# A change to a kernel

A Trainium2 kernel in raw Bass. Each change is traced through the code before it is run; then its result is given, and at the end why.

## The inputs

From the reference program:

~~~python
kernel_name = 'mk_recurrent_d2_jaxref_r4_41cfc6'
~~~

The reference program's inputs, by name, type and shape:

~~~text
L0_attn_x: float32 [4, 1024, 256]
L0_attn_qkv_w: float32 [256, 768]
L0_attn_qkv_b: float32 [768]
L0_attn_proj_w: float32 [256, 256]
L0_attn_proj_b: float32 [256]
L0_attn_rel_bias: float32 [127, 16]
L0_ffn_w_router: float32 [256, 32]
L0_ffn_w_gate: float32 [32, 256, 256]
L0_ffn_w_up: float32 [32, 256, 256]
L0_ffn_w_down: float32 [32, 256, 256]
L1_attn_Wq: float32 [256, 256]
L1_attn_bq: float32 [256]
L1_attn_Wk: float32 [256, 256]
L1_attn_bk: float32 [256]
L1_attn_Wv: float32 [256, 256]
L1_attn_bv: float32 [256]
L1_ffn_Wg: float32 [256, 8]
L1_ffn_bg: float32 [8]
L1_ffn_W1: float32 [8, 256, 1024]
L1_ffn_b1: float32 [8, 1024]
L1_ffn_W2: float32 [8, 1024, 256]
L1_ffn_b2: float32 [8, 256]
~~~

## The kernel

This version passes the check below. Parts that the changes do not touch are left out, as marked.

~~~python
import numpy as np
import concourse.bass as bass
from concourse import mybir
F32 = mybir.dt.float32
I32 = mybir.dt.int32
ALU = mybir.AluOpType
ACT = mybir.ActivationFunctionType
AX = mybir.AxisListType
P = 128
BATCH, SEQ, D = 4, 1024, 256
T = BATCH * SEQ
NT = T // P
KD = D // P
LN_EPS = 1e-5
HEADS, WIN = 16, 64
HD = D // HEADS
PAIRS = HEADS // 2
E0, F0 = 32, 256
CAP = -(-5 * T // (4 * E0))
SLOTS0 = E0 * CAP
E1, F1, TOPK = 8, 1024, 2
PAIR_SLOTS, SINGLE_SLOTS, PAIRS_BEFORE = T * TOPK // (2 * P), E1, 18
SLOT_TILES = [2] * PAIRS_BEFORE + [1] * SINGLE_SLOTS + [2] * (PAIR_SLOTS - PAIRS_BEFORE)
SLOT_AT = [*range(0, 2 * PAIRS_BEFORE, 2), *range(2 * PAIR_SLOTS, 2 * PAIR_SLOTS + SINGLE_SLOTS),
           *range(2 * PAIRS_BEFORE, 2 * PAIR_SLOTS, 2)]
NSLOT = len(SLOT_TILES)
TILES1 = sum(SLOT_TILES)
SLOTS1 = TILES1 * P
assert PAIRS_BEFORE % 2 == 0 and (T * TOPK + E1 * (P - 1)) // P <= TILES1
KF1, WEXP = F1 // P, KD * F1 + F1 // P * D + F1 // P + D
UNIT_EPS, TOPK_EPS = 1e-8, 1e-8
CONST_COLS = {}
def constants():
    p = np.arange(P)
    parts = [
# ... lines 36 to 40 left out
        ("iota0", np.tile(np.arange(E0), (P, 1))),
        ("iota0_low", np.tile(np.arange(E0) - E0, (P, 1))),
        ("iota1_low", np.tile(np.arange(E1) - E1, (P, 1))),
        ("token", (np.arange(NT) * P)[None, :] + p[:, None] + 1),
        ("row_no", np.tile(np.arange(P), (P, 1))),
        ("row_aside", T + 1 + np.arange(TILES1)[None, :] % 2 * P + p[:, None]),
        ("slot_start", np.tile(np.array(SLOT_AT) * P, (P, 1))),
    ]
    at = 0
# ... lines 50 to 63 left out
CONSTS = constants()
class Waits:
    def __init__(self, engine):
        self.engine, self.seen = engine, {}
    def wait_ge(self, sem, value):
        if self.seen.get(sem, 0) < value:
            self.engine.wait_ge(sem, value)
            self.seen[sem] = value
class Count:
    def __init__(self):
        self.n = 0
    def step(self):
        self.n += 1
        return 1
class Use:
    def __init__(self, bank, before, filled, emptied):
        self.bank, self.before, self.filled, self.emptied = bank, before, filled, emptied
class Banks:
    def __init__(self):
        self.fills, self.frees, self.use = [0] * 8, [0] * 8, {}
    def take(self, item, bank, frees=1):
        before = self.frees[bank]
        self.fills[bank] += 1
        self.frees[bank] += frees
        self.use[item] = Use(bank, before, self.fills[bank], self.frees[bank])
GT = 4 * CAP // P
GROUP = 4
UNITS, UW, UT, SR, PR0, STEPS = NT // 2, 4, 2 * P, 2, 3, 2 * NT
FIRST_TILES = 7
RR, TILES0, ROWS_AT_ONCE = 4, SLOTS0 // P, 8
FIRST_EXPERT_STEP = 8
POOL_STEPS = [*range(9), *range(50, STEPS)]
QUARTERS = NT // 4
def schedule0(banks):
    plan, turns = [], {"misc": 0, "gu": 0}
    def bank_of(kind):
        turns[kind] += 1
        return {"misc": (2, 3), "gu": (4, 5)}[kind][turns[kind] % 2]
    def add(what, *at):
        item = (what, *at)
        plan.append(item)
        if what in ("q", "v", "pturn", "oturn", "proj", "rows", "down"):
            banks.take(item, bank_of("misc"))
        elif what == "k":
            banks.take(item, bank_of("misc"), 2)
        elif what == "gu":
            banks.take(item, bank_of("gu"))
        elif what == "score":
            banks.take(item, at[0] % 2)
        elif what == "pv":
            banks.take((*item, 0), 6)
            banks.take((*item, 1), 7)
        elif what == "turn":
            layer, g = at
            for t in range(g, g + 8, 2):
                banks.take(("turn", layer, t // 2), (4, 5)[(t // 2) % 2])
        elif what == "logits0" and at[0] in (8, 24):
            banks.take(("logits0", at[0] // 16), 6 + at[0] // 16)
        elif what == "route0_count":
            for i in range(2):
                banks.take(("before0", i), 4 + i)
                banks.take(("total0", i), 6 + i)
        elif what == "route0_sum":
            banks.take(item, 4)
        elif what == "fold":
            for n in range(3):
                for c in range(KD):
                    banks.take(("wf", n, c), c)
            banks.take(("bf",), 2)
        elif what == "route1":
            banks.take(item, 4)
    def routing():
        for what in ("best", "hot", "count", "put", "rows", "sum", "known", "get", "gate"):
            add(f"route0_{what}")
            yield
# ... lines 139 to 191 left out
    def advance(generator, n=1):
        return [next(generator, generator) for _ in range(n)][-1] is generator
    route, ffn, combine = routing(), experts(), combination()
    def turned(g):
        add("turn", 0, g)
        add("logits0", g)
# ... lines 198 to 230 left out
    for _ in combine:
        pass
    return plan
CH = 2 * P
CHUNKS, PER_BATCH = T // CH, SEQ // CH
QQ, KK, VV = 0, 1, 2
HR, FIRST_H_BANK = 3, 2
WR = 3
XR = 3
YR = 6
ROW_GROUPS = [(k, t) for t in range(0, NT, ROWS_AT_ONCE) for k in range(TOPK)]
DX = D + E1
XS_AT = PAIRS_BEFORE + SINGLE_SLOTS
IN_ORDER = NSLOT - 8
PASS_AT_ONCE = 2
STORE_AT = IN_ORDER + QUARTERS // PASS_AT_ONCE + 1
FR, SR1, PR1 = 6, 3, 3
NO_ROW = 2 * T
def schedule1(banks):
    plan, turns = [], {"spectra": 0}
    def add(what, *at):
        item = (what, *at)
        plan.append(item)
        if what == "spectra":
            for n in (KK, VV, QQ):
                turns["spectra"] += 1
                banks.take(("spectra", at[0], n), turns["spectra"] % 2)
        elif what == "nyq_count":
            banks.take(("nyq_upto",), 2)
            banks.take(("nyq_total",), 3)
        elif what == "route1_count":
            banks.take(("before1",), 4)
            banks.take(("total1",), 5)
        elif what == "nyq_turn":
            banks.take(item, 6)
        elif what in ("rows_of", "inverse"):
            banks.take(item, 7)
        elif what == "xg_turn":
            banks.take(item, 6)
        elif what == "w1":
            if at[0] == 0:
                for c in range(HR):
                    banks.take((*item, c), FIRST_H_BANK + c)
        elif what == "w2":
            banks.take(item, 5)
# ... lines 276 to 286 left out
    for n in range(WR):
        add("load_weights", n)
    add("rows_of")
    for n in range(2):
        add("load_rows1", n)
    add("nyq_turn")
    add("spectra", 2)
    add("bind", 0)
    add("magnitudes", 1)
    add("route1_rest")
    add("xg_turn", 0)
    unstored = list(range(IN_ORDER, NSLOT))
    for n in range(NSLOT):
        ch = n + 1
        if n + 2 < NSLOT:
            add("load_rows1", n + 2)
        if n >= IN_ORDER:
            for q in range(QUARTERS)[PASS_AT_ONCE * (n - IN_ORDER):][:PASS_AT_ONCE]:
                add("load_pass", q)
        add("w1", n)
        if n + 1 < NSLOT:
            add("xg_turn", n + 1)
        passing = range(QUARTERS)[PASS_AT_ONCE * (n - 1 - IN_ORDER):][:PASS_AT_ONCE] if n > IN_ORDER else ()
        if n > IN_ORDER:
            add("final", n - 1)
        for q in passing:
            add("pass", q)
        if ch + 2 < CHUNKS:
            add("spectra", ch + 2)
        if ch < CHUNKS:
# ... lines 317 to 319 left out
            add("magnitudes", ch + 1)
        if ch - 1 < CHUNKS:
            add("inverse", ch - 1)
        for q in passing:
            add("store_pass", q)
        add("y1_out", n)
        if IN_ORDER <= n + 1 < NSLOT:
            add("load_sums", n + 1)
        if n + WR < NSLOT:
            add("load_weights", n + WR)
        if XS_AT <= n < XS_AT + QUARTERS:
            add("load_xs", n - XS_AT)
        if n >= STORE_AT:
            for _ in range(2):
                add("store_final", unstored.pop(0))
    for n in unstored[:-1]:
        add("store_final", n)
    add("final", NSLOT - 1)
    add("store_final", NSLOT - 1)
    add("last")
    return plan
def build(nc, a, out):
    top, SBUF_END = [16512], 229344
    def place(name, shape, dtype=F32):
        size = 4
        for n in shape[1:]:
            size *= n
        t = nc.alloc_sbuf_tensor_at(name, list(shape), dtype, offset=top[0])
        top[0] += -(-size // 32) * 32
        assert top[0] <= SBUF_END, (name, top[0])
        return t
    def dram(name, shape):
        return nc.dram_tensor(name, shape, F32, kind="Internal").ap()
    signal = nc.alloc_semaphore
    PS = nc.alloc_psum_tensor("PS", [P, 8, 512], F32)
# ... lines 355 to 359 left out
    free = [signal(f"bank{b}_free") for b in range(8)]
    xn0_dram, result0 = dram("xn0_dram", (T, D)), dram("result0", (SLOTS0, D))
    xn0_view = xn0_dram.rearrange("(t p) d -> p t d", p=P)
    xn_dram, sums = dram("xn_dram", (T, DX)), dram("sums", (T + 2 * P, D))
    wf_dram = dram("wf_dram", (P, 3 * KD * (D + 1)))
    xs_dram = dram("xs_dram", (T, 2 * D))
    x_view = a["x"].rearrange("(t p) d -> p t d", p=P)
    xs_view = xs_dram.rearrange("(t p) (h d) -> p h t d", p=P, h=2)
    x1_view = xs_view[:, 0, :, :]
    xn_view = xn_dram.rearrange("(t p) d -> p t d", p=P)
    out_view = out.rearrange("(t p) d -> p t d", p=P)
    sums_view = sums[0:T, :].rearrange("(t p) d -> p t d", p=P)
    const = place("const", [P, CONSTS[0].shape[1]])
    C = {n: const[:, lo:hi] for n, (lo, hi) in CONST_COLS.items()}
    ident = C["ident"]
# ... lines 375 to 377 left out
    token_of = place("token_of", [P, TILES1], I32)
    sum_to = place("sum_to", [P, TILES1], I32)
# ... lines 380 to 385 left out
    NB = D + 1
    RN = E1 + 3
# ... lines 388 to 394 left out
    X = place("X", [P, NT, D])
    xn_base = top[0]
    XN = place("XN", [P, NT, D])
    after_xn = top[0]
    XT = place("XT", [P, NT // 2, KD, 2 * P])
    s_base = top[0]
    S = place("S", [P, NT, D])
# ... lines 402 to 429 left out
    KB = place("KB", [P, KD, UW, 4, WIN])
    VW = 2 * HD + 1
    VB = place("VB", [P, 2, 2, PAIRS, 2, VW])
# ... lines 433 to 436 left out
    PT = place("PT", [P, 2, KD, 4, P])
    after_pt = top[0]
    inv_sum = place("inv_sum", [P, KD, 4, 2])
    O = place("O", [P, 2, PAIRS, HD])
    OT = place("OT", [P, 2, P])
# ... lines 442 to 487 left out
    slot_f = place("slot_f", [P, TOPK, NT])
    slot1 = place("slot1", [P, TOPK, NT], I32)
    weight1 = place("weight1", [P, TOPK, NT])
    number1 = place("number1", [P, TOPK, NT])
    turn_of = tmp1[:, 0:2 * TOPK * NT // E1, :].rearrange("p (a k n) e -> p a k (n e)", a=2, k=TOPK)
    weight_of = place("weight_of", [P, 2, NT, E1])
    tile_i = place("tile_i", [P, TOPK, NT], I32)
    tile_f = place("tile_f", [P, TOPK, NT])
    in_tile = place("in_tile", [P, TOPK, NT])
# ... lines 497 to 501 left out
    row_token = place("row_token", [P, TILES1])
# ... lines 503 to 515 left out
    Z = place("Z", [P, 3, 3, 2, CH])
    SQ = place("SQ", [P, 2, 3, 2, CH])
    MAG = place("MAG", [P, 3, 3, CH])
    PR = place("PR", [P, 2, 4, CH])
    RUN = place("RUN", [P, 2, 2, CH])
    U = place("U", [P, 2, 2, CH])
    s1 = place("s1", [P, 2, 2, D])
    KF = KF1
    top[0] = persistent_top
    WE = place("WE", [P, WR, WEXP])
# ... lines 526 to 528 left out
    b1 = [WE[:, i, KD * F1 + KF * D:KD * F1 + KF * D + KF] for i in range(WR)]
    b2 = [WE[:, i, WEXP - D:WEXP] for i in range(WR)]
    top[0] = persistent_top + -(-4 * WR * WEXP // 32) * 32
    xg = place("xg", [P, XR, 2, DX])
    xgT = place("xgT", [P, 2, KD, 2 * P])
    chosen = place("chosen", [P, NSLOT, E1])
    part_w = place("part_w", [P, 2, 2, E1])
    slot_w = place("slot_w", [P, 2, 2])
    assert top[0] <= after_xn
    top[0] = s_base
    hT = place("hT", [P, 2, KF, 2 * P])
    y1 = place("y1", [P, YR, 2, D])
    so_far = place("so_far", [P, 2, 2, D])
    assert top[0] <= work
    top[0] = after_xn
    xs = [place(f"xs{q}", [P, 2, 4, D]) for q in range(QUARTERS // 2)]
    assert top[0] <= s_base
    top[0] = work
    xs += [place(f"xs{q}", [P, 2, 4, D]) for q in range(QUARTERS // 2, QUARTERS)]
    sums_of = place("sums_of", [P, PR1, 4, D])
    gate_of = place("gate_of", [P, 4, D])
    xs_of = place("xs_of", [P, SR1, 2, 2 * D])
    fin = place("fin", [P, FR, 2, D])
    const_in = signal("const_in")
    x_in = [signal(f"x{q}_in") for q in range(QUARTERS)]
# ... lines 554 to 560 left out
    route, count_ready, reset_ready = signal("route"), signal("count_ready"), signal("reset_ready")
# ... lines 562 to 579 left out
    x1_saved, xn_saved = signal("x1_saved"), signal("xn_saved")
    def wait_layer0_end(w):
        u = use["proj", NT - 1]
        w.wait_ge(free[u.bank], u.emptied)
        for i in range(2):
            w.wait_ge(y0_out[i], 16 * E0)
# ... lines 586 to 589 left out
    centered1, exp1_ready, hot1_ready, slot1_ready = signal("centered1"), signal("exp1_ready"), signal("hot1_ready"), signal("slot1_ready")
# ... lines 591 to 595 left out
    rows_cut, hot_tile_found, hot_tile_ready = signal("rows_cut"), signal("hot_tile_found"), signal("hot_tile_ready")
    hot_row_ready, hot_used = signal("hot_row_ready"), signal("hot_used")
    row_step, rows_ready, number_step = signal("row_step"), signal("rows_ready"), signal("number_step")
    we_in = [signal(f"weights{i}_in") for i in range(WR)]
    xg_in = [signal(f"xg{i}_in") for i in range(XR)]
    y1_out = signal("y1_out")
    sums_zeroed, weights_saved = signal("sums_zeroed"), signal("weights_saved")
    weight_step, chosen_ready, slot_w_step, y_biased, y_summed = (signal("weight_step"), signal("chosen_ready"),
                                                                  signal("slot_w_step"), signal("y_biased"), signal("y_summed"))
    so_far_in = [signal(f"so_far{i}_in") for i in range(2)]
    gated_pass, gate_step, pass_ready, pass_stored = (signal("gated_pass"), signal("gate_step"), signal("pass_ready"),
                                                      signal("pass_stored"))
    xs_of_in = [signal(f"xs_of{i}_in") for i in range(SR1)]
    gated_fin, fin_step, fin_ready = signal("gated_fin"), signal("fin_step"), signal("fin_ready")
    stored = [signal(f"stored{i}") for i in range(2)]
    def wait_x_free(w):
        w.wait_ge(x1_saved, 16 * QUARTERS)
        w.wait_ge(xn_saved, 16 * (NT // 8))
        last = use["turn", 1, NT // 2 - 1]
        w.wait_ge(full[last.bank], last.filled)
    def wait_rows_known(w):
        w.wait_ge(rows_ready, 3)
        w.wait_ge(weights_saved, 16)
        w.wait_ge(chosen_ready, 1)
    def wait_attn1_end(w):
        for i in range(2):
            w.wait_ge(s1_saved[i], 16 * (CHUNKS // 2))
        w.wait_ge(ran, 2 * CHUNKS)
        w.wait_ge(summed, 2 * CHUNKS)
    def wait_sums(w, n):
        w.wait_ge(y1_out, 16 * sum(SLOT_TILES[:n + 1]))
    def tensor(e):
        w = Waits(e)
        def fill_from(u):
            w.wait_ge(free[u.bank], u.before)
        def emptied(item):
            w.wait_ge(free[use[item].bank], use[item].emptied)
        def turn(layer, g):
            w.wait_ge(const_in, 16)
            for pair in range(g // 2, g // 2 + 4):
                u = use["turn", layer, pair]
                fill_from(u)
                out_v = PS[:, u.bank, :].rearrange("p (k n) -> p k n", k=KD)
                for k in range(KD):
                    for j in range(2):
                        w.wait_ge(ln_xn, NT * layer + 2 * pair + j + 1)
                        m = e.transpose(out_v[:, k, j * P:(j + 1) * P], XN[:, 2 * pair + j, k * P:(k + 1) * P], ident)
                m.then_inc(full[u.bank], 1)
# ... lines 644 to 819 left out
        for what, *at in plan1:
# ... lines 821 to 875 left out
            elif what == "xg_turn":
# ... lines 877 to 880 left out
                out_v = PS[:, u.bank, :].rearrange("p (k n) -> p k n", k=KD)
                for j in range(SLOT_TILES[n]):
                    for k in range(KD):
                        m = e.transpose(out_v[:, k, j * P:(j + 1) * P], xg[:, n % XR, j, k * P:(k + 1) * P], ident)
                m.then_inc(full[u.bank], 1)
            elif what == "w1":
                n, = at
# ... lines 888 to 910 left out
    def vector(e):
        w = Waits(e)
        step, nyq_n, inv_n, bind_n = Count(), Count(), Count(), Count()
        def filled_by(u):
            w.wait_ge(full[u.bank], u.filled)
# ... lines 916 to 941 left out
        def over_experts(v, n_e):
            return v.unsqueeze(2).to_broadcast([P, NT, n_e])
        def over_tiles(v, n_e):
            return v.unsqueeze(1).to_broadcast([P, NT, n_e])
        def routed():
            w.wait_ge(route, step.n)
        def first_best(scores, best, iota_low, n_e, tmp, hot, first):
            routed()
            e.tensor_tensor(tmp, scores, over_experts(best, n_e), ALU.is_equal).then_inc(route, step.step())
            routed()
            e.scalar_tensor_tensor(out=tmp, in0=tmp, scalar=-float(n_e), in1=over_tiles(iota_low, n_e), op0=ALU.mult,
                                   op1=ALU.add).then_inc(route, step.step())
            routed()
            e.tensor_reduce(first, tmp, AX.X, ALU.min).then_inc(route, step.step())
            routed()
            e.tensor_scalar(first, first, float(n_e), None, ALU.add).then_inc(route, step.step())
            routed()
            return e.tensor_tensor(hot, over_tiles(iota_low, n_e), over_experts(first, n_e), ALU.is_equal)
        def make_reset(reset):
            e.memset(reset, 1.0).then_inc(route, step.step())
            routed()
            e.memset(reset[:, :, 0:1], 0.0).then_inc(reset_ready, 1)
# ... lines 964 to 986 left out
        for what, *at in plan0:
# ... lines 988 to 1151 left out
            elif what == "proj":
                t, = at
                u = use["proj", t]
                filled_by(u)
                w.wait_ge(sums_zeroed, 16)
                if t >= FIRST_TILES:
                    w.wait_ge(gate_ready, 1)
                    w.wait_ge(rows0_known, 1)
# ... lines 1160 to 1199 left out
        def nyq_done():
            w.wait_ge(nyq_step, nyq_n.n)
        def inv_done():
            w.wait_ge(inv_step, inv_n.n)
        for what, *at in plan1:
# ... lines 1205 to 1274 left out
            elif what == "route1_slots":
# ... lines 1276 to 1319 left out
                    e.tensor_reduce(slot_f[:, k, :], tmp1[:, :, :], AX.X, ALU.add).then_inc(route, step.step())
                routed()
                e.tensor_copy(slot1[:, :, :], slot_f[:, :, :]).then_inc(slot1_ready, 1)
                for i, (least, shift) in enumerate(((PAIRS_BEFORE * 2 * P, SINGLE_SLOTS * P),
                                                    (PAIR_SLOTS * 2 * P, -(PAIR_SLOTS - PAIRS_BEFORE) * 2 * P - SINGLE_SLOTS * P))):
                    e.tensor_scalar(turn_of[:, i, :, :], slot_f[:, :, :], float(least), float(shift), ALU.is_ge,
                                    ALU.mult).then_inc(number_step, 1)
                w.wait_ge(number_step, 2)
                e.tensor_tensor(turn_of[:, 0, :, :], turn_of[:, 0, :, :], turn_of[:, 1, :, :], ALU.add).then_inc(number_step, 1)
                w.wait_ge(number_step, 3)
                e.tensor_tensor(turn_of[:, 0, :, :], turn_of[:, 0, :, :], slot_f[:, :, :], ALU.add).then_inc(number_step, 1)
                w.wait_ge(number_step, 4)
                for k in range(TOPK):
                    e.tensor_tensor(number1[:, k, :], turn_of[:, 0, k, :], turn_of[:, 0, 1 - k, :], ALU.is_gt).then_inc(
                        number_step, 1)
                w.wait_ge(slot1_ready, 1)
                e.tensor_scalar(tile_i[:, :, :], slot1[:, :, :], P.bit_length() - 1, None, ALU.logical_shift_right).then_inc(
                    route, step.step())
                routed()
                e.tensor_copy(tile_f[:, :, :], tile_i[:, :, :]).then_inc(route, step.step())
                routed()
                e.scalar_tensor_tensor(out=in_tile[:, :, :], in0=tile_f[:, :, :], scalar=-float(P), in1=slot_f[:, :, :],
                                       op0=ALU.mult, op1=ALU.add).then_inc(rows_cut, 1)
                w.wait_ge(number_step, 4 + TOPK)
                e.scalar_tensor_tensor(out=number1[:, :, :], in0=number1[:, :, :], scalar=float(T),
                                       in1=C["token"].unsqueeze(1).to_broadcast([P, TOPK, NT]), op0=ALU.mult,
                                       op1=ALU.add).then_inc(rows_cut, 1)
# ... lines 1347 to 1370 left out
            elif what == "rows_of":
# ... lines 1372 to 1396 left out
                e.tensor_tensor(row_empty[:, :], row_empty[:, :], C["row_aside"], ALU.mult).then_inc(row_step, 1)
                e.tensor_scalar(row_later[:, :], row_later[:, :], -float(NO_ROW), float(NO_ROW), ALU.mult,
                                ALU.add).then_inc(row_step, 1)
                e.tensor_scalar(row_v[:, :], row_token[:, :], 0.0, None, ALU.max).then_inc(row_step, 1)
                w.wait_ge(row_step, 7)
                e.tensor_copy(token_of[:, :], row_v[:, :]).then_inc(rows_ready, 1)
                e.tensor_tensor(row_to[:, 0, :], row_empty[:, :], row_token[:, :], ALU.add).then_inc(row_step, 1)
                e.tensor_tensor(row_to[:, 1, :], row_later[:, :], row_v[:, :], ALU.add).then_inc(row_step, 1)
                w.wait_ge(row_step, 9)
                e.tensor_copy(sum_to[:, :], row_to[:, 0, :]).then_inc(rows_ready, 1)
                e.tensor_copy(out_to[:, :], row_to[:, 1, :]).then_inc(rows_ready, 1)
            elif what == "route1_weights":
# ... lines 1409 to 1475 left out
            elif what == "w2":
# ... lines 1477 to 1479 left out
                w.wait_ge(chosen_ready, 1)
                if n >= 2:
                    w.wait_ge(y_summed, sum(SLOT_TILES[:n - 1]))
                e.tensor_tensor(part_w[:, i, 0:tiles, :], xg[:, n % XR, 0:tiles, D:DX],
                                chosen[:, n, :].unsqueeze(1).to_broadcast([P, tiles, E1]), ALU.mult).then_inc(slot_w_step, 1)
                w.wait_ge(slot_w_step, 2 * n + 1)
                e.tensor_reduce(slot_w[:, i, 0:tiles], part_w[:, i, 0:tiles, :], AX.X, ALU.add).then_inc(slot_w_step, 1)
# ... lines 1487 to 1497 left out
                for j in range(tiles):
                    if n < IN_ORDER:
                        e.tensor_scalar(y1[:, n % YR, j, :], y1[:, n % YR, j, :], slot_w[:, i, j:j + 1], None,
                                        ALU.mult).then_inc(y_summed, 1)
                    else:
                        w.wait_ge(so_far_in[i], 16 * sum(SLOT_TILES[IN_ORDER + (n - IN_ORDER) % 2:n + 1:2]))
                        e.scalar_tensor_tensor(out=y1[:, n % YR, j, :], in0=y1[:, n % YR, j, :],
                                               scalar=slot_w[:, i, j:j + 1], in1=so_far[:, i, j, :], op0=ALU.mult,
                                               op1=ALU.add).then_inc(y_summed, 1)
            elif what == "pass":
                q, = at
# ... lines 1509 to 1531 left out
    def scalar(e):
        w = Waits(e)
        def filled_by(u):
            w.wait_ge(full[u.bank], u.filled)
# ... lines 1536 to 1673 left out
        for what, *at in plan1:
# ... lines 1675 to 1738 left out
            elif what == "final":
                n, = at
                i, nth = n % FR, n - IN_ORDER
                w.wait_ge(y_summed, sum(SLOT_TILES[:n + 1]))
                if n - FR >= IN_ORDER:
                    w.wait_ge(stored[n % 2], 16 * sum(SLOT_TILES[IN_ORDER + n % 2:n - FR + 1:2]))
                e.activation(fin[:, i, 0:SLOT_TILES[n], :], y1[:, n % YR, 0:SLOT_TILES[n], :], ACT.Tanh, bias=0.0,
                             scale=0.5).then_inc(gated_fin, 1)
    def gpsimd(e):
        w = Waits(e)
        def load_rows0(n):
            w.wait_ge(rows0_known, 1)
            w.wait_ge(xn0_saved, 16 * (NT // 8))
            w.wait_ge(ln_xn, NT)
            if n >= RR:
                u = use["rows", n - RR]
                w.wait_ge(full[u.bank], u.filled)
            e.indirect_dma_start(
                out=rows0[:, n % RR, :], out_offset=None, in_=xn0_dram,
                in_offset=bass.IndirectOffsetOnAxis(ap=token0_of[:, n:n + 1], axis=0), bounds_check=T - 1,
                oob_is_err=False).then_inc(rows_in[n % RR], 16)
        e.memset(S[:, 0, :], 0.0).then_inc(filled, 1)
        w.wait_ge(filled, 1)
        w.wait_ge(x_in[-1], 16)
        e.dma_start(sums.rearrange("(p r) d -> p r d", p=P),
                    S[:, 0:1, :].to_broadcast([P, NT + 2, D])).then_inc(sums_zeroed, 16)
        e.memset(KB[:, :, :, :, :], 0.0).then_inc(filled, 1)
        e.memset(VB[:, :, :, :, :, :], 0.0).then_inc(filled, 1)
        w.wait_ge(filled, 3)
# ... lines 1768 to 1813 left out
        for what, *at in plan1:
# ... lines 1815 to 1831 left out
            elif what == "load_rows1":
                n, = at
                w.wait_ge(rows_ready, 1)
                if n < XR:
                    wait_x_free(w)
                    w.wait_ge(weights_saved, 16)
                else:
                    last = use["xg_turn", n - XR]
                    w.wait_ge(full[last.bank], last.filled)
                    w.wait_ge(slot_w_step, 2 * (n - XR) + 1)
                for j in range(SLOT_TILES[n]):
                    tile = SLOT_AT[n] + j
                    e.indirect_dma_start(
                        out=xg[:, n % XR, j, :], out_offset=None, in_=xn_dram,
                        in_offset=bass.IndirectOffsetOnAxis(ap=token_of[:, tile:tile + 1], axis=0), bounds_check=T - 1,
                        oob_is_err=False).then_inc(xg_in[n % XR], 16)
            elif what == "y1_out":
                n, = at
                w.wait_ge(rows_ready, 3)
                w.wait_ge(y_summed, sum(SLOT_TILES[:n + 1]))
                if n == 0:
                    w.wait_ge(sums_zeroed, 16)
                elif n < IN_ORDER:
                    wait_sums(w, n - 1)
                else:
                    for q in range(min(PASS_AT_ONCE * (n + 1 - IN_ORDER), QUARTERS)):
                        w.wait_ge(x_in[q], 80)
                for j in range(SLOT_TILES[n]):
                    tile = SLOT_AT[n] + j
                    e.indirect_dma_start(
                        out=sums, out_offset=bass.IndirectOffsetOnAxis(ap=sum_to[:, tile:tile + 1], axis=0),
                        in_=y1[:, n % YR, j, :], in_offset=None, bounds_check=T + 2 * P - 1, oob_is_err=True,
                        compute_op=ALU.add if n < IN_ORDER else ALU.bypass).then_inc(y1_out, 16)
            elif what == "load_sums":
                n, = at
                w.wait_ge(rows_ready, 1)
                wait_sums(w, n - 1)
                w.wait_ge(y_summed, sum(SLOT_TILES[:n - 1]))
                for j in range(SLOT_TILES[n]):
                    tile = SLOT_AT[n] + j
                    e.indirect_dma_start(
                        out=so_far[:, n % 2, j, :], out_offset=None, in_=sums[0:T, :],
                        in_offset=bass.IndirectOffsetOnAxis(ap=token_of[:, tile:tile + 1], axis=0), bounds_check=T - 1,
                        oob_is_err=False).then_inc(so_far_in[n % 2], 16)
                if n >= IN_ORDER:
                    r = n % SR1
                    wait_attn1_end(w)
                    w.wait_ge(x1_saved, 16 * QUARTERS)
                    if n - SR1 >= IN_ORDER:
                        w.wait_ge(fin_ready, n - SR1 - IN_ORDER + 1)
                    for j in range(SLOT_TILES[n]):
                        tile = SLOT_AT[n] + j
                        e.indirect_dma_start(
                            out=xs_of[:, r, j, :], out_offset=None, in_=xs_dram,
                            in_offset=bass.IndirectOffsetOnAxis(ap=token_of[:, tile:tile + 1], axis=0), bounds_check=T - 1,
                            oob_is_err=False).then_inc(xs_of_in[r], 16)
            elif what == "store_final":
                n, = at
                i = n % FR
# ... lines 1891 to 1893 left out
                for j in range(SLOT_TILES[n]):
                    tile = SLOT_AT[n] + j
                    e.indirect_dma_start(
                        out=out, out_offset=bass.IndirectOffsetOnAxis(ap=out_to[:, tile:tile + 1], axis=0),
                        in_=fin[:, i, j, :], in_offset=None, bounds_check=T - 1, oob_is_err=False).then_inc(stored[n % 2], 16)
            elif what == "last":
                for i in range(2):
                    w.wait_ge(stored[i], 16 * sum(SLOT_TILES[IN_ORDER + i::2]))
    def sync(e):
        w = Waits(e)
        def load_gate_up(ex):
            if ex >= 2:
                u = use["gu", ex - 2, 1]
                w.wait_ge(full[u.bank], u.filled)
            for n, name in enumerate(("w_gate", "w_up")):
                e.dma_start(wgt0[:, ex % 2, n, :, :], a[name][ex].rearrange("(k p) n -> p k n", p=P)).then_inc(gu_in[ex % 2], 16)
        def load_down(ex):
            if ex >= 2:
                u = use["down", ex - 2]
                w.wait_ge(full[u.bank], u.filled)
            e.dma_start(wgt0[:, ex % 2, 2, :, :], a["w_down"][ex].rearrange("(k p) n -> p k n", p=P)).then_inc(dn_in[ex % 2], 16)
# ... lines 1915 to 1960 left out
                q, = at
                w.wait_ge(x1_ready, q + 1)
                e.dma_start(x1_view[:, 4 * q:4 * q + 4, :], X[:, 4 * q:4 * q + 4, :]).then_inc(x1_saved, 16)
        def load_xs(q):
            four = slice(4 * q, 4 * q + 4)
            for half in range(2):
                e.dma_start(xs[q][:, half, :, :], xs_view[:, half, four, :]).then_inc(x_in[q], 16)
        for what, *at in plan1:
            if what == "layer1_first":
                u = use["v", UNITS - 1]
# ... lines 1971 to 2024 left out
def kernel(**inputs):
# ... lines 2026 to 2051 left out
    for name, v in data.items():
        arrays[f"in_{name}"] = np.ascontiguousarray(v)
        a[name] = nc.dram_tensor(f"in_{name}", v.shape, mybir.dt.from_np(v.dtype), kind="ExternalInput").ap()
    out = nc.dram_tensor("out", (T, D), F32, kind="ExternalOutput").ap()
# ... lines 2056 to 2059 left out
~~~

## The check

Each version is built for the chip and then run in the instruction-level simulator with its race detector on. The run must end, and the outputs must be finite and agree with the reference within bounds. A version can fail by a data race, a semaphore race, a deadlock, NaN or inf, wrong values, a read of memory that it has not written, or a refusal by the build. The simulator fills memory that was never written with NaN and refuses most reads of bytes that still belong to an earlier tile. The race detector takes semaphore waits and drains, with what follows from them, as order. Queue order serves between TensorE's matmuls and transposes, except in the row-tile case below; on another engine it does not order a compute instruction's write after an earlier compute instruction's read, whatever the distance. It also counts as data races, when nothing orders them, two engines on one PSUM bank and 32-partition quadrant, reads included; two matmuls from different row tiles of one tiling mode into one bank and quadrant; and two Pool instructions in which different Q7 cores both read or both write the same 16 partitions, the cores being counted from each operand's start partition. A wait on an engine's compute instruction covers its earlier compute instructions. Most reads of SBUF or PSUM bytes last written under another tensor's name are refused, padding included.

## Change 1, to the kernel above

~~~diff
--- before.py
+++ after.py
@@ -20,9 +20,10 @@
 SLOTS0 = E0 * CAP
 E1, F1, TOPK = 8, 1024, 2
 PAIR_SLOTS, SINGLE_SLOTS, PAIRS_BEFORE = T * TOPK // (2 * P), E1, 18
-SLOT_TILES = [2] * PAIRS_BEFORE + [1] * SINGLE_SLOTS + [2] * (PAIR_SLOTS - PAIRS_BEFORE)
-SLOT_AT = [*range(0, 2 * PAIRS_BEFORE, 2), *range(2 * PAIR_SLOTS, 2 * PAIR_SLOTS + SINGLE_SLOTS),
-           *range(2 * PAIRS_BEFORE, 2 * PAIR_SLOTS, 2)]
+MIXED = range(PAIRS_BEFORE, PAIRS_BEFORE + SINGLE_SLOTS)
+SLOT_TILES = [2] * PAIRS_BEFORE + [1, 2] * SINGLE_SLOTS + [2] * (PAIR_SLOTS - MIXED.stop)
+SLOT_AT = [*range(0, 2 * MIXED.start, 2), *[at for n in MIXED for at in (2 * PAIR_SLOTS + n - MIXED.start, 2 * n)],
+           *range(2 * MIXED.stop, 2 * PAIR_SLOTS, 2)]
 NSLOT = len(SLOT_TILES)
 TILES1 = sum(SLOT_TILES)
 SLOTS1 = TILES1 * P
@@ -43,7 +44,7 @@
         ("iota1_low", np.tile(np.arange(E1) - E1, (P, 1))),
         ("token", (np.arange(NT) * P)[None, :] + p[:, None] + 1),
         ("row_no", np.tile(np.arange(P), (P, 1))),
-        ("row_aside", T + 1 + np.arange(TILES1)[None, :] % 2 * P + p[:, None]),
+        ("row_aside", 3 * T + 1 + np.arange(TILES1)[None, :] % 2 * P + p[:, None]),
         ("slot_start", np.tile(np.array(SLOT_AT) * P, (P, 1))),
     ]
     at = 0
@@ -236,15 +237,14 @@
 QQ, KK, VV = 0, 1, 2
 HR, FIRST_H_BANK = 3, 2
 WR = 3
-XR = 3
+XR = 4
 YR = 6
 ROW_GROUPS = [(k, t) for t in range(0, NT, ROWS_AT_ONCE) for k in range(TOPK)]
 DX = D + E1
-XS_AT = PAIRS_BEFORE + SINGLE_SLOTS
-IN_ORDER = NSLOT - 8
+XS_AT = PAIRS_BEFORE
+IN_ORDER = NSLOT - 6
 PASS_AT_ONCE = 2
-STORE_AT = IN_ORDER + QUARTERS // PASS_AT_ONCE + 1
-FR, SR1, PR1 = 6, 3, 3
+FR, SR1, PR1 = 5, 2, 3
 NO_ROW = 2 * T
 def schedule1(banks):
     plan, turns = [], {"spectra": 0}
@@ -287,7 +287,7 @@
     for n in range(WR):
         add("load_weights", n)
     add("rows_of")
-    for n in range(2):
+    for n in range(XR - 1):
         add("load_rows1", n)
     add("nyq_turn")
     add("spectra", 2)
@@ -295,22 +295,21 @@
     add("magnitudes", 1)
     add("route1_rest")
     add("xg_turn", 0)
-    unstored = list(range(IN_ORDER, NSLOT))
+    def passes(n):
+        return range(QUARTERS)[PASS_AT_ONCE * (n - IN_ORDER):][:PASS_AT_ONCE] if n >= IN_ORDER else ()
     for n in range(NSLOT):
         ch = n + 1
-        if n + 2 < NSLOT:
-            add("load_rows1", n + 2)
-        if n >= IN_ORDER:
-            for q in range(QUARTERS)[PASS_AT_ONCE * (n - IN_ORDER):][:PASS_AT_ONCE]:
-                add("load_pass", q)
+        if n + XR - 1 < NSLOT:
+            add("load_rows1", n + XR - 1)
+        for q in passes(n):
+            add("load_pass", q)
+        for q in passes(n - 1):
+            add("pass", q)
         add("w1", n)
         if n + 1 < NSLOT:
             add("xg_turn", n + 1)
-        passing = range(QUARTERS)[PASS_AT_ONCE * (n - 1 - IN_ORDER):][:PASS_AT_ONCE] if n > IN_ORDER else ()
         if n > IN_ORDER:
             add("final", n - 1)
-        for q in passing:
-            add("pass", q)
         if ch + 2 < CHUNKS:
             add("spectra", ch + 2)
         if ch < CHUNKS:
@@ -320,19 +319,17 @@
             add("magnitudes", ch + 1)
         if ch - 1 < CHUNKS:
             add("inverse", ch - 1)
-        for q in passing:
-            add("store_pass", q)
-        add("y1_out", n)
+        if n + 1 < NSLOT:
+            add("y1_out", n)
         if IN_ORDER <= n + 1 < NSLOT:
             add("load_sums", n + 1)
+        for q in passes(n - 1):
+            add("store_pass", q)
         if n + WR < NSLOT:
             add("load_weights", n + WR)
-        if XS_AT <= n < XS_AT + QUARTERS:
-            add("load_xs", n - XS_AT)
-        if n >= STORE_AT:
-            for _ in range(2):
-                add("store_final", unstored.pop(0))
-    for n in unstored[:-1]:
+        if XS_AT <= n < XS_AT + 2 * QUARTERS and n < IN_ORDER:
+            add("load_xs", *divmod(n - XS_AT, 2))
+    for n in range(IN_ORDER, NSLOT - 1):
         add("store_final", n)
     add("final", NSLOT - 1)
     add("store_final", NSLOT - 1)
@@ -360,15 +357,15 @@
     free = [signal(f"bank{b}_free") for b in range(8)]
     xn0_dram, result0 = dram("xn0_dram", (T, D)), dram("result0", (SLOTS0, D))
     xn0_view = xn0_dram.rearrange("(t p) d -> p t d", p=P)
-    xn_dram, sums = dram("xn_dram", (T, DX)), dram("sums", (T + 2 * P, D))
+    xn_dram, table = dram("xn_dram", (T, DX)), dram("table", (3 * T + 2 * P, D))
     wf_dram = dram("wf_dram", (P, 3 * KD * (D + 1)))
-    xs_dram = dram("xs_dram", (T, 2 * D))
+    of_token = table[0:3 * T, :].rearrange("(t h) d -> t (h d)", h=3)
     x_view = a["x"].rearrange("(t p) d -> p t d", p=P)
-    xs_view = xs_dram.rearrange("(t p) (h d) -> p h t d", p=P, h=2)
+    xs_view = table[0:3 * T, :].rearrange("(t p h) d -> p h t d", p=P, h=3)
     x1_view = xs_view[:, 0, :, :]
     xn_view = xn_dram.rearrange("(t p) d -> p t d", p=P)
     out_view = out.rearrange("(t p) d -> p t d", p=P)
-    sums_view = sums[0:T, :].rearrange("(t p) d -> p t d", p=P)
+    sums_view = xs_view[:, 2, :, :]
     const = place("const", [P, CONSTS[0].shape[1]])
     C = {n: const[:, lo:hi] for n, (lo, hi) in CONST_COLS.items()}
     ident = C["ident"]
@@ -529,7 +526,7 @@
     b1 = [WE[:, i, KD * F1 + KF * D:KD * F1 + KF * D + KF] for i in range(WR)]
     b2 = [WE[:, i, WEXP - D:WEXP] for i in range(WR)]
     top[0] = persistent_top + -(-4 * WR * WEXP // 32) * 32
-    xg = place("xg", [P, XR, 2, DX])
+    xg = [place(f"xg{i}", [P, 2, DX]) for i in range(XR - 1)]
     xgT = place("xgT", [P, 2, KD, 2 * P])
     chosen = place("chosen", [P, NSLOT, E1])
     part_w = place("part_w", [P, 2, 2, E1])
@@ -538,7 +535,7 @@
     top[0] = s_base
     hT = place("hT", [P, 2, KF, 2 * P])
     y1 = place("y1", [P, YR, 2, D])
-    so_far = place("so_far", [P, 2, 2, D])
+    xg.append(place(f"xg{XR - 1}", [P, 2, DX]))
     assert top[0] <= work
     top[0] = after_xn
     xs = [place(f"xs{q}", [P, 2, 4, D]) for q in range(QUARTERS // 2)]
@@ -547,7 +544,7 @@
     xs += [place(f"xs{q}", [P, 2, 4, D]) for q in range(QUARTERS // 2, QUARTERS)]
     sums_of = place("sums_of", [P, PR1, 4, D])
     gate_of = place("gate_of", [P, 4, D])
-    xs_of = place("xs_of", [P, SR1, 2, 2 * D])
+    xs_of = place("xs_of", [P, SR1, 2, 3 * D])
     fin = place("fin", [P, FR, 2, D])
     const_in = signal("const_in")
     x_in = [signal(f"x{q}_in") for q in range(QUARTERS)]
@@ -602,7 +599,6 @@
     sums_zeroed, weights_saved = signal("sums_zeroed"), signal("weights_saved")
     weight_step, chosen_ready, slot_w_step, y_biased, y_summed = (signal("weight_step"), signal("chosen_ready"),
                                                                   signal("slot_w_step"), signal("y_biased"), signal("y_summed"))
-    so_far_in = [signal(f"so_far{i}_in") for i in range(2)]
     gated_pass, gate_step, pass_ready, pass_stored = (signal("gated_pass"), signal("gate_step"), signal("pass_ready"),
                                                       signal("pass_stored"))
     xs_of_in = [signal(f"xs_of{i}_in") for i in range(SR1)]
@@ -881,7 +877,7 @@
                 out_v = PS[:, u.bank, :].rearrange("p (k n) -> p k n", k=KD)
                 for j in range(SLOT_TILES[n]):
                     for k in range(KD):
-                        m = e.transpose(out_v[:, k, j * P:(j + 1) * P], xg[:, n % XR, j, k * P:(k + 1) * P], ident)
+                        m = e.transpose(out_v[:, k, j * P:(j + 1) * P], xg[n % XR][:, j, k * P:(k + 1) * P], ident)
                 m.then_inc(full[u.bank], 1)
             elif what == "w1":
                 n, = at
@@ -1153,7 +1149,7 @@
                 t, = at
                 u = use["proj", t]
                 filled_by(u)
-                w.wait_ge(sums_zeroed, 16)
+                w.wait_ge(sums_zeroed, 32)
                 if t >= FIRST_TILES:
                     w.wait_ge(gate_ready, 1)
                     w.wait_ge(rows0_known, 1)
@@ -1320,27 +1316,26 @@
                     e.tensor_reduce(slot_f[:, k, :], tmp1[:, :, :], AX.X, ALU.add).then_inc(route, step.step())
                 routed()
                 e.tensor_copy(slot1[:, :, :], slot_f[:, :, :]).then_inc(slot1_ready, 1)
-                for i, (least, shift) in enumerate(((PAIRS_BEFORE * 2 * P, SINGLE_SLOTS * P),
-                                                    (PAIR_SLOTS * 2 * P, -(PAIR_SLOTS - PAIRS_BEFORE) * 2 * P - SINGLE_SLOTS * P))):
-                    e.tensor_scalar(turn_of[:, i, :, :], slot_f[:, :, :], float(least), float(shift), ALU.is_ge,
-                                    ALU.mult).then_inc(number_step, 1)
+                w.wait_ge(slot1_ready, 1)
+                e.tensor_scalar(tile_i[:, :, :], slot1[:, :, :], P.bit_length() - 1, None, ALU.logical_shift_right).then_inc(
+                    route, step.step())
+                routed()
+                e.tensor_copy(tile_f[:, :, :], tile_i[:, :, :]).then_inc(route, step.step())
+                routed()
+                e.scalar_tensor_tensor(out=in_tile[:, :, :], in0=tile_f[:, :, :], scalar=-float(P), in1=slot_f[:, :, :],
+                                       op0=ALU.mult, op1=ALU.add).then_inc(rows_cut, 1)
+                last_pair, aside = 2 * PAIR_SLOTS, 2 * MIXED.start - 0.5 - 2 * 2 * PAIR_SLOTS
+                e.tensor_scalar(turn_of[:, 1, :, :], tile_f[:, :, :], float(last_pair), None, ALU.is_ge).then_inc(number_step, 1)
+                w.wait_ge(number_step, 1)
+                e.scalar_tensor_tensor(out=turn_of[:, 0, :, :], in0=tile_f[:, :, :], scalar=aside, in1=turn_of[:, 1, :, :],
+                                       op0=ALU.add, op1=ALU.mult).then_inc(number_step, 1)
                 w.wait_ge(number_step, 2)
-                e.tensor_tensor(turn_of[:, 0, :, :], turn_of[:, 0, :, :], turn_of[:, 1, :, :], ALU.add).then_inc(number_step, 1)
+                e.tensor_tensor(turn_of[:, 0, :, :], turn_of[:, 0, :, :], tile_f[:, :, :], ALU.add).then_inc(number_step, 1)
                 w.wait_ge(number_step, 3)
-                e.tensor_tensor(turn_of[:, 0, :, :], turn_of[:, 0, :, :], slot_f[:, :, :], ALU.add).then_inc(number_step, 1)
-                w.wait_ge(number_step, 4)
                 for k in range(TOPK):
                     e.tensor_tensor(number1[:, k, :], turn_of[:, 0, k, :], turn_of[:, 0, 1 - k, :], ALU.is_gt).then_inc(
                         number_step, 1)
-                w.wait_ge(slot1_ready, 1)
-                e.tensor_scalar(tile_i[:, :, :], slot1[:, :, :], P.bit_length() - 1, None, ALU.logical_shift_right).then_inc(
-                    route, step.step())
-                routed()
-                e.tensor_copy(tile_f[:, :, :], tile_i[:, :, :]).then_inc(route, step.step())
-                routed()
-                e.scalar_tensor_tensor(out=in_tile[:, :, :], in0=tile_f[:, :, :], scalar=-float(P), in1=slot_f[:, :, :],
-                                       op0=ALU.mult, op1=ALU.add).then_inc(rows_cut, 1)
-                w.wait_ge(number_step, 4 + TOPK)
+                w.wait_ge(number_step, 3 + TOPK)
                 e.scalar_tensor_tensor(out=number1[:, :, :], in0=number1[:, :, :], scalar=float(T),
                                        in1=C["token"].unsqueeze(1).to_broadcast([P, TOPK, NT]), op0=ALU.mult,
                                        op1=ALU.add).then_inc(rows_cut, 1)
@@ -1398,11 +1393,12 @@
                 e.tensor_scalar(row_later[:, :], row_later[:, :], -float(NO_ROW), float(NO_ROW), ALU.mult,
                                 ALU.add).then_inc(row_step, 1)
                 e.tensor_scalar(row_v[:, :], row_token[:, :], 0.0, None, ALU.max).then_inc(row_step, 1)
-                w.wait_ge(row_step, 7)
+                e.tensor_scalar(row_token[:, :], row_token[:, :], 3.0, 2.0, ALU.mult, ALU.add).then_inc(row_step, 1)
+                w.wait_ge(row_step, 8)
                 e.tensor_copy(token_of[:, :], row_v[:, :]).then_inc(rows_ready, 1)
                 e.tensor_tensor(row_to[:, 0, :], row_empty[:, :], row_token[:, :], ALU.add).then_inc(row_step, 1)
                 e.tensor_tensor(row_to[:, 1, :], row_later[:, :], row_v[:, :], ALU.add).then_inc(row_step, 1)
-                w.wait_ge(row_step, 9)
+                w.wait_ge(row_step, 10)
                 e.tensor_copy(sum_to[:, :], row_to[:, 0, :]).then_inc(rows_ready, 1)
                 e.tensor_copy(out_to[:, :], row_to[:, 1, :]).then_inc(rows_ready, 1)
             elif what == "route1_weights":
@@ -1480,7 +1476,7 @@
                 w.wait_ge(chosen_ready, 1)
                 if n >= 2:
                     w.wait_ge(y_summed, sum(SLOT_TILES[:n - 1]))
-                e.tensor_tensor(part_w[:, i, 0:tiles, :], xg[:, n % XR, 0:tiles, D:DX],
+                e.tensor_tensor(part_w[:, i, 0:tiles, :], xg[n % XR][:, 0:tiles, D:DX],
                                 chosen[:, n, :].unsqueeze(1).to_broadcast([P, tiles, E1]), ALU.mult).then_inc(slot_w_step, 1)
                 w.wait_ge(slot_w_step, 2 * n + 1)
                 e.tensor_reduce(slot_w[:, i, 0:tiles], part_w[:, i, 0:tiles, :], AX.X, ALU.add).then_inc(slot_w_step, 1)
@@ -1500,9 +1496,9 @@
                         e.tensor_scalar(y1[:, n % YR, j, :], y1[:, n % YR, j, :], slot_w[:, i, j:j + 1], None,
                                         ALU.mult).then_inc(y_summed, 1)
                     else:
-                        w.wait_ge(so_far_in[i], 16 * sum(SLOT_TILES[IN_ORDER + (n - IN_ORDER) % 2:n + 1:2]))
+                        w.wait_ge(xs_of_in[i], 16 * sum(SLOT_TILES[IN_ORDER + (n - IN_ORDER) % SR1:n + 1:SR1]))
                         e.scalar_tensor_tensor(out=y1[:, n % YR, j, :], in0=y1[:, n % YR, j, :],
-                                               scalar=slot_w[:, i, j:j + 1], in1=so_far[:, i, j, :], op0=ALU.mult,
+                                               scalar=slot_w[:, i, j:j + 1], in1=xs_of[:, i, j, 2 * D:3 * D], op0=ALU.mult,
                                                op1=ALU.add).then_inc(y_summed, 1)
             elif what == "pass":
                 q, = at
@@ -1760,8 +1756,10 @@
         e.memset(S[:, 0, :], 0.0).then_inc(filled, 1)
         w.wait_ge(filled, 1)
         w.wait_ge(x_in[-1], 16)
-        e.dma_start(sums.rearrange("(p r) d -> p r d", p=P),
-                    S[:, 0:1, :].to_broadcast([P, NT + 2, D])).then_inc(sums_zeroed, 16)
+        e.dma_start(table[0:3 * T, :].rearrange("(p r h) d -> p r h d", p=P, h=3)[:, :, 2, :],
+                    S[:, 0:1, :].to_broadcast([P, NT, D])).then_inc(sums_zeroed, 16)
+        e.dma_start(table[3 * T:, :].rearrange("(p r) d -> p r d", p=P),
+                    S[:, 0:1, :].to_broadcast([P, 2, D])).then_inc(sums_zeroed, 16)
         e.memset(KB[:, :, :, :, :], 0.0).then_inc(filled, 1)
         e.memset(VB[:, :, :, :, :, :], 0.0).then_inc(filled, 1)
         w.wait_ge(filled, 3)
@@ -1835,6 +1833,8 @@
                 if n < XR:
                     wait_x_free(w)
                     w.wait_ge(weights_saved, 16)
+                    if n == XR - 1:
+                        wait_rows_known(w)
                 else:
                     last = use["xg_turn", n - XR]
                     w.wait_ge(full[last.bank], last.filled)
@@ -1842,7 +1842,7 @@
                 for j in range(SLOT_TILES[n]):
                     tile = SLOT_AT[n] + j
                     e.indirect_dma_start(
-                        out=xg[:, n % XR, j, :], out_offset=None, in_=xn_dram,
+                        out=xg[n % XR][:, j, :], out_offset=None, in_=xn_dram,
                         in_offset=bass.IndirectOffsetOnAxis(ap=token_of[:, tile:tile + 1], axis=0), bounds_check=T - 1,
                         oob_is_err=False).then_inc(xg_in[n % XR], 16)
             elif what == "y1_out":
@@ -1850,7 +1850,7 @@
                 w.wait_ge(rows_ready, 3)
                 w.wait_ge(y_summed, sum(SLOT_TILES[:n + 1]))
                 if n == 0:
-                    w.wait_ge(sums_zeroed, 16)
+                    w.wait_ge(sums_zeroed, 32)
                 elif n < IN_ORDER:
                     wait_sums(w, n - 1)
                 else:
@@ -1859,32 +1859,24 @@
                 for j in range(SLOT_TILES[n]):
                     tile = SLOT_AT[n] + j
                     e.indirect_dma_start(
-                        out=sums, out_offset=bass.IndirectOffsetOnAxis(ap=sum_to[:, tile:tile + 1], axis=0),
-                        in_=y1[:, n % YR, j, :], in_offset=None, bounds_check=T + 2 * P - 1, oob_is_err=True,
+                        out=table, out_offset=bass.IndirectOffsetOnAxis(ap=sum_to[:, tile:tile + 1], axis=0),
+                        in_=y1[:, n % YR, j, :], in_offset=None, bounds_check=3 * T + 2 * P - 1, oob_is_err=True,
                         compute_op=ALU.add if n < IN_ORDER else ALU.bypass).then_inc(y1_out, 16)
             elif what == "load_sums":
                 n, = at
                 w.wait_ge(rows_ready, 1)
                 wait_sums(w, n - 1)
-                w.wait_ge(y_summed, sum(SLOT_TILES[:n - 1]))
+                r = n % SR1
+                wait_attn1_end(w)
+                w.wait_ge(x1_saved, 16 * QUARTERS)
+                if n - SR1 >= IN_ORDER:
+                    w.wait_ge(fin_ready, n - SR1 - IN_ORDER + 1)
                 for j in range(SLOT_TILES[n]):
                     tile = SLOT_AT[n] + j
                     e.indirect_dma_start(
-                        out=so_far[:, n % 2, j, :], out_offset=None, in_=sums[0:T, :],
+                        out=xs_of[:, r, j, :], out_offset=None, in_=of_token,
                         in_offset=bass.IndirectOffsetOnAxis(ap=token_of[:, tile:tile + 1], axis=0), bounds_check=T - 1,
-                        oob_is_err=False).then_inc(so_far_in[n % 2], 16)
-                if n >= IN_ORDER:
-                    r = n % SR1
-                    wait_attn1_end(w)
-                    w.wait_ge(x1_saved, 16 * QUARTERS)
-                    if n - SR1 >= IN_ORDER:
-                        w.wait_ge(fin_ready, n - SR1 - IN_ORDER + 1)
-                    for j in range(SLOT_TILES[n]):
-                        tile = SLOT_AT[n] + j
-                        e.indirect_dma_start(
-                            out=xs_of[:, r, j, :], out_offset=None, in_=xs_dram,
-                            in_offset=bass.IndirectOffsetOnAxis(ap=token_of[:, tile:tile + 1], axis=0), bounds_check=T - 1,
-                            oob_is_err=False).then_inc(xs_of_in[r], 16)
+                        oob_is_err=False).then_inc(xs_of_in[r], 16)
             elif what == "store_final":
                 n, = at
                 i = n % FR
@@ -1961,10 +1953,8 @@
                 q, = at
                 w.wait_ge(x1_ready, q + 1)
                 e.dma_start(x1_view[:, 4 * q:4 * q + 4, :], X[:, 4 * q:4 * q + 4, :]).then_inc(x1_saved, 16)
-        def load_xs(q):
-            four = slice(4 * q, 4 * q + 4)
-            for half in range(2):
-                e.dma_start(xs[q][:, half, :, :], xs_view[:, half, four, :]).then_inc(x_in[q], 16)
+        def load_xs(q, half):
+            e.dma_start(xs[q][:, half, :, :], xs_view[:, half, 4 * q:4 * q + 4, :]).then_inc(x_in[q], 16)
         for what, *at in plan1:
             if what == "layer1_first":
                 u = use["v", UNITS - 1]
~~~

### Trace

1. The diff, in order.
- Slot layout: `SLOT_TILES`, `SLOT_AT` interleave the single slots with pairs.
- `row_aside` base becomes 3T+1.
- `XR` 3→4, `XS_AT` 18, `IN_ORDER` NSLOT-6, `FR` 6→5, `SR1` 3→2; `STORE_AT` goes.
- `schedule1`: load distance, `pass` before `w1`, no `y1_out` for the last slot, half-size `load_xs`, all `store_final` after the loop.
- DRAM: `sums` and `xs_dram` merge into `table`, three rows per token.
- `xg` becomes a list, its fourth buffer in the S region; `so_far` and its semaphores go; `xs_of` widens to 3*D.
- `sums_zeroed` waits become 32, from two DMAs.
- `route1_slots`: turn computed from tiles; `number_step` ends at 5.
- `rows_of`: in-place `row_token` = 3*row_token+2; `row_step` waits 8 and 10.
- `w2`, `load_rows1`, `y1_out`, `load_sums`, `load_xs` follow.

2. Slots. NT=32, PAIR_SLOTS=32, MIXED=range(18,26). `SLOT_TILES` has 18+16+6=40 entries, sum 36+24+12=72. `SLOT_AT` is 0..34 by 2, then 64,36,65,38,...,71,50, then 52..62: 40 entries covering tiles 0..71 once. IN_ORDER=34, and slots 34..39 are all pairs.

3. Does the turn value match this order? For tile≥64 the value is (tile+36-0.5-128)+tile. Tile 64 gives 35.5, between tiles 35 and 36; tile 65 gives 37.5; tile 71 gives 49.5, before tile 50. That is the slot order. Waits 1, 2, 3 separate the dependent writes of `turn_of`, and 3+TOPK=5 matches five increments. `tile_f` is covered by the `routed()` before `in_tile`.

4. Table rows. A token at row_token=t goes to 3t+2, the third row of its triple. An empty row has -1, giving 3(-1)+2=-1, and -1+3T+1+offset = 3T+offset, at most 3T+255, which is the bound. `of_token` row t holds 3*D columns, with the sum at 2*D:3*D, as `w2` reads. Zeroing covers h=2 of every token (128*32 rows) and the 256 tail rows; each DMA adds 16, hence 32. These agree.

5. `rows_of` at instruction level. The lines are:
`e.tensor_scalar(row_v[:, :], row_token[:, :], 0.0, None, ALU.max).then_inc(row_step, 1)`
`e.tensor_scalar(row_token[:, :], row_token[:, :], 3.0, 2.0, ...).then_inc(row_step, 1)`
`w.wait_ge(row_step, 8)`.
The first reads `row_token` as increment 7; the second writes all of `row_token` as increment 8. Does a wait separate them? None is printed between the two adjacent lines; the wait for 8 comes after both. The check takes only semaphore waits and drains as order on Vector, and it does not let queue order cover a write after an earlier read. The two accesses overlap in all 128×72 elements. This is an unordered read and write on every run. The Trainium skill likewise warns that Vector's pipeline flush does not serve as a data fence for a following same-engine access, though the case it measures is read after write.

6. Could the earlier wait cover it? `w.wait_ge(row_step, 7)`, which stood after `row_v`, was replaced by 8. Nothing else between names a semaphore. The suspicion stands.

7. The `fin` ring with FR=5. In `final`, `i = n % FR`; the reuse guard is `w.wait_ge(stored[n % 2], 16 * sum(SLOT_TILES[IN_ORDER + n % 2:n - FR + 1:2]))`. Slots 34..39 use fin 4,0,1,2,3,4. Only n=39 reuses. Its predecessor 34 was stored on `stored[0]`, but n%2=1, so the wait is on `stored[1]` for sum(SLOT_TILES[35:35:2])=0. `Waits` emits nothing for 0. With FR=6 the parities matched; with 5 they do not.

8. Does another wait put store 34 before `final` 39? Scalar waits for `y_summed` through slot 39. Vector's step there waits on `xs_of_in[1]` from `load_sums` 39, which Pool issues before any `store_final`. Nothing follows the stores of 34, which are now issued after the main loop. So `final` 39 may write fin[4] while the two scatter DMAs of slot 34 read it. This is a second data race, and it could also put wrong rows in `out`.

9. `xs_of` ring, SR1=2. Slot 36 reuses buffer 0 and waits `fin_ready` ≥ 36-2-34+1=1, slot 34's finish. The `w2` count for 36 is 16*(2+2)=64, both loads of buffer 0. `load_sums` 36 waits for that finish and is issued after `y1_out` 35, while `final` 34 does not depend on 36, so no cycle shows here. The producer of `fin_ready` is left out.

10. `xg` ring. Slots 0..2 load first, slot 3 at n=0 with `wait_rows_known`; slot 4 waits for `xg_turn` 0 and `slot_w_step` ≥1. The fourth buffer takes 2*264*4=2112 bytes against 4096 bytes of `so_far`, and `xs_of` stays 2*2*768*4=12288 = 3*2*512*4, so space does not grow in the S and work regions. What else lived in the S bytes is partly left out.

11. `load_xs` runs n=18..33 through `divmod`, giving (0,0)..(7,1): sixteen DMAs, two per quarter, so the 80 total of `x_in` is kept. The dropped `y1_out` 39 has no printed consumer: `load_sums` 39 waits through slot 38 only.

12. Weighing. The arithmetic, the ordering of turns and the table addressing hold. Two unordered pairs remain: the in-place scaling of `row_token` right behind the `row_v` read, met first and on every schedule, and the `fin` reuse whose wait fell to zero on the wrong semaphore. Both are of the same kind, so the forecast is that the race detector will report a data race, first at `row_token`.

Verdict before the run: it fails with a data race (chance of passing: 4 in 100).

### Result

The version failed with a data race.

~~~text
RaceCondition: Single-core race (core 0)
WRITE(fin_191) without proper synchronization with prior op READ(fin_191) that updates stored0 to 16, but this WRITE only waited on stored0 >= 0. The prior op is SDMA packets on SWDGE queue 0 (qPoolDynamic) engines 0,1,2,3,4,5,6,7,8,9,10,11,12,13,14,15 (#292 on engine 0).
Prior Instruction I-11386 :  PL DMACopy out=[dt.float32@out_set:[[256, 4096], [1, 256]]] in=[dt.float32@fin_191_set+2048:[[2560, 128], [1, 256]], dt.int32@out_to_55_set+52:[[72, 128], [1, 1]], R[Pool_val_4095_11384]] queue=qPoolDynamic mode=Copy oob_is_err=False cce_op=AluOpType.bypass single_packet=False ant_dge_precooked=False  update:S[stored0]+=16
Current Instruction I-10224 : ACT Activation wait:S[y_summed]>=72 out=[dt.float32@fin_191_set+2048:[[2560, 128], [1, 512]]] in=[dt.float32@y1_178_set+1536:[[3072, 128], [1, 512]], 0, 0.5, 0] func=ActivationFunctionType.Tanh  update:S[gated_fin]++1
~~~

## Trying a fix

Steps 7 and 8 found it: `fin_191+2048` is buffer 4, read by slot 34's store (`out_to` column 52, `stored0` to 16) and written by `final` 39 (`y_summed>=72`, `stored0 >= 0`). `FR = 6` gives all six slots their own buffer. Step 5's `row_token` overwrite gets its wait too.

~~~diff
--- before.py
+++ after.py
@@ -245,5 +245,5 @@
 IN_ORDER = NSLOT - 6
 PASS_AT_ONCE = 2
-FR, SR1, PR1 = 5, 2, 3
+FR, SR1, PR1 = 6, 2, 3
 NO_ROW = 2 * T
 def schedule1(banks):
@@ -1394,4 +1394,5 @@
                                 ALU.add).then_inc(row_step, 1)
                 e.tensor_scalar(row_v[:, :], row_token[:, :], 0.0, None, ALU.max).then_inc(row_step, 1)
+                w.wait_ge(row_step, 7)
                 e.tensor_scalar(row_token[:, :], row_token[:, :], 3.0, 2.0, ALU.mult, ALU.add).then_inc(row_step, 1)
                 w.wait_ge(row_step, 8)
~~~

Slots 34 to 39 take buffers 4, 5, 0, 1, 2, 3, so no `fin` buffer is reused and `stored` serves only `last`. `fin` returns to 12288 bytes per partition; `xs_of` kept its size, so the work region ends where the passing kernel's did. The wait for 7 follows seven increments and cannot block. The remaining risk is a fault hidden behind the first, most likely in table accesses or left-out lines around `store_final`. Chance of passing: 83 in 100.

The patched version passed the check.

The pass confirms that the `fin` race is gone and the space total fits. It was not run on a chip. Six buffers for slots 34 to 39 cure the fault, at the price of the change's smaller `fin` ring. The wait for `row_step` 7 was not tested alone, so its need is unproven. "`stored` serves only `last`" guesses at lines 1891 to 1893. The guard in `final` still picks its semaphore by parity and would need mending for an odd `FR` with which a buffer is reused.

## Why change 1 failed

The deciding rule, from the check, is that a write must be ordered after the completion of the earlier read, by semaphore waits or drains or by what follows from them. Before the change `n` and `n - FR` had one parity, and slot 38 waited for the whole of slot 32. A chip would be exposed too: the Trainium skill's DMA page makes the full completion count the ordering an author has. Slot 34's rows could reach `out` wrong (not run).

The trace in hindsight. The first-ranked cause was wrong: the trace put the `row_token` pair first and the reported `fin` pair second. Steps 7 and 8 found the real fault exactly.

Step 5 is false in "This is an unordered read and write on every run", as a race that the check reports. `final` 39 needs the rows that `rows_of` made known, so the failing run had passed those lines, without a wait between them, before it stopped at `fin`. What satisfies the checker there is not printed. Step 12 is false, in the same sense, in "Two unordered pairs remain" and in its forecast "first at `row_token`": the run passed that pair unreported and stopped at `fin`. Step 6's "The suspicion stands" falls with it.

The patched version adds a wait at `row_token` as well, so its pass says nothing more on that pair. It does settle, for the check, the doubts over what produces `fin_ready` and what else lived in the S bytes.

To carry over. When a ring's depth changes, recompute for each reusing slot which semaphore its predecessor's store increments and what count the guard asks for. A guard that takes its semaphore from the parity of the new slot names its predecessor's only at an even depth. At an odd depth it fits only if no buffer is reused or something else gives the order. A sum that comes to 0 is no wait.
